# A change to a kernel

A Trainium2 kernel in Tile for eight cores. Each change is traced through the code before it is run; then its result is given, and at the end why.

## The inputs

From the reference program:

~~~python
kernel_name = 'mk_adaln_d1_jaxref_r8_2b9be3'
~~~

The reference program's inputs, by name, type and shape, before any split over the cores:

~~~text
L0_attn_x: bfloat16 [8, 512, 128]
L0_attn_Wq: bfloat16 [128, 128]
L0_attn_bq: bfloat16 [128]
L0_attn_Wk: bfloat16 [128, 128]
L0_attn_bk: bfloat16 [128]
L0_attn_Wv: bfloat16 [128, 128]
L0_attn_bv: bfloat16 [128]
L0_attn_Wp: bfloat16 [128, 128]
L0_attn_bp: bfloat16 [128]
L0_ffn_shared_gate: bfloat16 [256, 128]
L0_ffn_shared_up: bfloat16 [256, 128]
L0_ffn_shared_down: bfloat16 [128, 256]
L0_ffn_gate_w: bfloat16 [8, 128, 256]
L0_ffn_up_w: bfloat16 [8, 128, 256]
L0_ffn_down_w: bfloat16 [8, 256, 128]
L0_ffn_router_w: bfloat16 [8, 128]
L0_ffn_routing_bias: bfloat16 [8]
L0_c: bfloat16 [8, 128]
L0_wmod: bfloat16 [128, 768]
~~~

## The kernel

This version passes the check below.

~~~python
import numpy as np
import ml_dtypes
import concourse.bass as bass
import concourse.tile as tile
from concourse import mybir
BF = mybir.dt.bfloat16
FH = mybir.dt.float16
F32 = mybir.dt.float32
ALU = mybir.AluOpType
ACTF = mybir.ActivationFunctionType
ET = mybir.EngineType
AX = mybir.AxisListType
NH = 16
DH = 8
NE = 8
EPS = 1e-5
NC_ = 4
BANKS = {"S": 3, "y": 1, "m": 1, "P": 4, "sl": 4, "sk": 99}
def input_shard_spec():
    b = ("core_a", "core_b", "hbm")
    return {"L0_attn_x": (b, None, None), "L0_c": (b, None)}
def _consts():
    ident = np.eye(128, dtype=np.float32)
    hm = (np.arange(128)[:, None] // DH == np.arange(NH)[None, :]).astype(np.float32)
    iota = np.broadcast_to(np.arange(NE, dtype=np.float32)[None, :], (128, NE))
    b = np.concatenate([ident, hm, iota], axis=1).astype(ml_dtypes.bfloat16)
    return np.concatenate([ident.astype(np.float16).view(np.uint16), b.view(np.uint16)], axis=1).view(ml_dtypes.bfloat16)
LAT = {"T": 190.0, "A": 190.0, "V": 140.0, "G": 80.0, "D": 1800.0}
SAME = {"T": 0.0, "A": 120.0, "V": 130.0, "G": 60.0, "D": 0.0}
LOOK = {"V": 1200.0}
BOUND = 70.0
NWARM = 75
WSTEP = 107.0
XS = ("dma", "dma", "pe", "pe")
XE = ("V", "V", "V", "V")
HP_ = ("VGV", "VGV", "VVV", "VVV")
UM = ("VVV", "VVV", "AAA", "AAA")
SLACK = 60.0
class Buf:
    def __init__(self, tag, make):
        self.tag, self.make, self.users, self.t = tag, make, [], None
    def __getitem__(self, k):
        if self.t is None:
            self.t = self.make()
        return self.t[k]
class Plan:
    def __init__(self):
        self.ops = []
        self.lastw = {}
        self.readers = {}
    def op(self, e, dur, fn, r="", w="", p=0.0, bufs=(), at=0.0):
        o = dict(i=len(self.ops), w=w, e=e, dur=dur, fn=fn, p=p, bufs=list(bufs), at=at, deps=set())
        for n in r.split():
            assert n in self.lastw, n
            o["deps"].add(self.lastw[n])
            self.readers.setdefault(n, []).append(o["i"])
        for n in w.split():
            if n in self.lastw:
                o["deps"].add(self.lastw[n])
            o["deps"].update(x for x in self.readers.get(n, ()) if x != o["i"])
            self.lastw[n] = o["i"]
            self.readers[n] = []
        o["deps"].discard(o["i"])
        for b in o["bufs"]:
            b.users.append(o["i"])
        self.ops.append(o)
        return o
    def run(self, look=150.0):
        ops = self.ops
        n = len(ops)
        fin = [None] * n
        sta = [None] * n
        free = dict.fromkeys("TAVGD", 0.0)
        slots = {t: [0.0] * k for t, k in BANKS.items()}
        held = {}
        left = {}
        for o in ops:
            for b in o["bufs"]:
                left[id(b)] = len(b.users)
        todo = {e: [o for o in ops if o["e"] == e] for e in "TAVGD"}
        order = []
        def ready(o):
            t = o["at"]
            for d in o["deps"]:
                if fin[d] is None:
                    return None
                de = ops[d]["e"]
                t = max(t, fin[d] + (SAME[de] if de == o["e"] else LAT[de]))
            for b in o["bufs"]:
                if id(b) not in held:
                    if not slots[b.tag]:
                        return None
                    t = max(t, min(slots[b.tag]))
            return t
        while len(order) < n:
            best = None
            for e in "DTAVG":
                c = []
                for o in todo[e]:
                    t = ready(o)
                    if t is not None:
                        c.append((max(t, free[e]), o["p"], o["i"], o))
                if not c:
                    continue
                t0 = min(x[0] for x in c)
                c.sort(key=lambda z: (z[1], z[2]))
                x = next(z for z in c if z[0] <= t0 + look)
                if e in LOOK:
                    u = next((z for z in c if z[0] <= t0 + LOOK[e]), x)
                    if u[1] < -50000:
                        x = u
                for z in c:
                    if z[0] + (z[3]["dur"](z[0]) if callable(z[3]["dur"]) else z[3]["dur"]) <= x[0] + (SLACK if x[1] < -50000 else 0.0):
                        x = z
                        break
                if best is None or x[0] < best[0]:
                    best = x
            assert best is not None, "planner deadlock"
            t, _, _, o = best
            d = o["dur"](t) if callable(o["dur"]) else o["dur"]
            sta[o["i"]], fin[o["i"]] = t, t + d
            free[o["e"]] = t + d
            todo[o["e"]].remove(o)
            order.append(o)
            for b in o["bufs"]:
                if id(b) not in held:
                    s = min(slots[b.tag])
                    slots[b.tag].remove(s)
                    held[id(b)] = 0.0
                held[id(b)] = max(held[id(b)], t + d + LAT[o["e"]])
                left[id(b)] -= 1
                if left[id(b)] == 0:
                    slots[b.tag].append(held[id(b)])
        order.sort(key=lambda o: (sta[o["i"]], o["i"]))
        self.sta, self.fin = sta, fin
        return order
def mmc(n):
    return lambda t: n * (0.835 if t < 4930 else 0.425 if t < 8350 else 0.515)
def kernel(tc, ins, outs):
    nc = tc.nc
    out = outs[0]
    V, A, T, G, S = nc.vector, nc.scalar, nc.tensor, nc.gpsimd, nc.sync
    cst = nc.inline_tensor(_consts(), name="cst")
    pl = Plan()
    op = pl.op
    with (
        tc.sbuf_pool(name="w", bufs=1) as wp,
        tc.sbuf_pool(name="s", bufs=4) as sp,
        tc.sbuf_pool(name="pt", bufs=4) as pp,
        tc.tile_pool(name="dram", bufs=1, space=bass.MemoryType.DRAM) as dp,
        tc.psum_pool(name="ps", bufs=3) as ps,
        tc.psum_pool(name="ps1", bufs=1) as ps1,
    ):
        def sb(shape, dt, name):
            return wp.tile(shape, dt, name=name)
        x = sb([128, 4, 128], BF, "x")
        w4 = sb([128, 4, 128], BF, "w4")
        ct = sb([128, 1], BF, "ct")
        cs = sb([128, 280], BF, "cs")
        wmod = sb([128, 768], BF, "wmod")
        b4 = sb([128, 4], BF, "b4")
        bb = sb([128, 4], F32, "bb")
        rw = sb([8, 128], BF, "rw")
        rbb = sb([128, 8], BF, "rbb")
        gw = sb([128, 9, 256], BF, "gw")
        uw = sb([128, 9, 256], BF, "uw")
        dw = sb([128, 9, 2, 128], BF, "dw")
        sg = sb([128, 2, 128], BF, "sg")
        su = sb([128, 2, 128], BF, "su")
        sd = sb([128, 256], BF, "sd")
        mhalf = sb([128, 4], F32, "mhalf")
        eb = sb([128, 4], F32, "eb")
        onesh = sb([128, 128], FH, "onesh")
        vaug = sb([128, 4, NH, 9], FH, "vaug")
        identh = cs[:, 0:128].bitcast(FH)
        ident = cs[:, 128:256]
        hm = cs[:, 256:272]
        iota = cs[:, 272:280]
        every = [sb([128, 8, 128], BF, "every%d" % c) for c in range(NC_)]
        cc = []
        def ps_buf(tag, shape, dt, name):
            pool = ps if tag == "S" else ps1
            return Buf(tag, lambda: pool.tile(shape, dt, name=name, tag=tag))
        def load(eng, dst, src, name, at):
            op("D", 0.0, lambda: eng.dma_start(out=dst, in_=src), w=name, at=at, p=len(pl.ops))
        dmas = [
            (S, x[:], ins["L0_attn_x"][0].rearrange("(p j) c -> p j c", j=4), "x", 2230),
            (A, wmod[:], ins["L0_wmod"][:, :], "wmod", 3000),
            (S, ct[:], ins["L0_c"].rearrange("a k -> k a"), "ct", 3000),
            (A, cs[:], cst[:, :], "cs", 3350),
            (S, w4[:, 0], ins["L0_attn_Wq"][:, :], "wq", 3700),
            (S, w4[:, 1], ins["L0_attn_Wk"][:, :], "wk", 4050),
            (G, b4[:, 0:1], ins["L0_attn_bq"][:].unsqueeze(1), "bq", 3900),
            (G, b4[:, 1:2], ins["L0_attn_bk"][:].unsqueeze(1), "bk", 4050),
            (S, w4[:, 2], ins["L0_attn_Wv"][:, :], "wv", 4400),
            (S, w4[:, 3], ins["L0_attn_Wp"][:, :], "wp", 4800),
            (S, b4[:, 2:3], ins["L0_attn_bv"][:].unsqueeze(1), "bv", 5200),
            (S, b4[:, 3:4], ins["L0_attn_bp"][:].unsqueeze(1), "bp", 5600),
            (S, sg[:], ins["L0_ffn_shared_gate"].rearrange("(p i) h -> p i h", i=2), "sg", 6200),
            (S, su[:], ins["L0_ffn_shared_up"].rearrange("(p i) h -> p i h", i=2), "su", 6600),
            (S, sd[:], ins["L0_ffn_shared_down"][:, :], "sd", 7000),
            (S, rw[:], ins["L0_ffn_router_w"][:, :], "rw", 7400),
            (S, rbb[:], ins["L0_ffn_routing_bias"][:].partition_broadcast(128), "rbb", 7800),
            (S, gw[:, 0:8], ins["L0_ffn_gate_w"].rearrange("e h i -> h e i"), "gw", 9800),
            (S, uw[:, 0:8], ins["L0_ffn_up_w"].rearrange("e h i -> h e i"), "uw", 11400),
            (S, dw[:, 0:8], ins["L0_ffn_down_w"].rearrange("e (p i) h -> p e i h", i=2), "dw", 13000),
        ]
        for eng, dst, src, nm, at in dmas:
            eng.dma_start(out=dst, in_=src)
            op("D", 0.0, lambda: None, w=nm, at=at - 1800.0, p=-1e7)
        zz = sb([128, 128], BF, "zz")
        warm = ps_buf("y", [128, 128], F32, "warm")
        op("V", 40, lambda: V.memset(zz[:], 0.0), w="zz", at=300, p=-1e6)
        for i in range(NWARM):
            op("T", mmc(128), lambda: T.matmul(warm[:, 0:128], zz[:], zz[:], start=True, stop=True), r="zz", bufs=[warm], at=300 + WSTEP * i, p=1e9)
        P0 = -1000.0
        k_ = [P0]
        def nxt():
            k_[0] += 1
            return k_[0]
        e1 = sb([128, 1], F32, "e1")
        cT = sb([128, 2], BF, "cT")
        sw = sb([128, 4, 128], FH, "sw")
        al = sb([128, 4], F32, "al")
        wT = sb([128, 4, 128], FH, "wT")
        mod = sb([128, 6], F32, "mod")
        op("G", 31, lambda: G.memset(mhalf[:], -0.5), w="mhalf", at=2500, p=nxt())
        op("G", 31, lambda: G.memset(eb[:], float(np.exp(-1.0))), w="eb", at=2500, p=nxt())
        op("A", 94, lambda: A.activation(e1[:], ct[:], ACTF.Exp, scale=-1.0), r="ct", w="e1", p=nxt())
        st1 = sb([128, 4, 6], F32, "st1")
        mv1 = sb([128, 4, 2], F32, "mv1")
        rs1 = [sb([128, 2], F32, "rs1_%d" % g) for g in range(2)]
        for g in range(2):
            for j in (2 * g, 2 * g + 1):
                op("V", 202, lambda j=j: V.bn_stats(st1[:, j], x[:, j]), r="x", w="st1%d" % j, p=nxt())
            for j in (2 * g, 2 * g + 1):
                op("V", 75, lambda j=j: V.bn_aggr(mv1[:, j], st1[:, j]), r="st1%d" % j, w="mv1%d" % j, p=nxt())
            op("G", 175, lambda g=g: G.tensor_scalar(rs1[g][:], mv1[:, 2 * g : 2 * g + 2, 1], EPS, None, ALU.add), r="mv1%d mv1%d" % (2 * g, 2 * g + 1), w="rs1%d" % g, p=nxt())
            op("G", 664, lambda g=g: G.tensor_tensor(rs1[g][:], rs1[g][:], mhalf[:, 0:2], ALU.pow), r="mhalf", w="rs1%d" % g, p=nxt())
        op("V", 69, lambda: V.tensor_scalar(e1[:], e1[:], 1.0, None, ALU.add), w="e1", p=P0 - 10)
        op("V", 75, lambda: V.reciprocal(e1[:], e1[:]), w="e1", p=P0 - 9)
        op("V", 69, lambda: V.tensor_scalar(cT[:, 0:1], ct[:], e1[:], None, ALU.mult), r="ct e1", w="cT", p=P0 - 8)
        op("V", 69, lambda: V.scalar_tensor_tensor(cT[:, 1:2], ct[:], e1[:], cT[:, 0:1], ALU.mult, ALU.subtract), r="ct e1", w="cT", p=P0 - 7)
        for i, n_ in enumerate("qk"):
            op("A", 200, lambda i=i: A.activation(sw[:, i], w4[:, i], ACTF.Sign), r="w" + n_, w="sw" + n_, p=nxt())
        op("G", 125, lambda: G.tensor_copy(bb[:, 0:2], b4[:, 0:2]), r="bq bk", w="bbqk", p=nxt() + 1)
        op("V", 335, lambda: V.tensor_reduce(al[:, 0:2], w4[:, 0:2], AX.X, ALU.add, apply_absolute_value=True), r="wq wk", w="alqk", p=-900)
        op("V", 70, lambda: V.tensor_scalar(al[:, 0:2], al[:, 0:2], 1.0 / 128, None, ALU.mult), w="alqk", p=-900)
        wtp = ps_buf("S", [128, 4, 512], FH, "wtp")
        for i in range(2):
            op("T", mmc(128), lambda i=i: T.transpose(wtp[:, 0, i * 128 : (i + 1) * 128], sw[:, i], identh), r="sw%s cs" % "qk"[i], w="wtp%d" % i, bufs=[wtp], p=nxt())
        op("A", 264, lambda: A.copy(wT[:, 0:2].rearrange("p a b -> p (a b)"), wtp[:, 0, 0:256]), r="wtp0 wtp1", w="wTqk", bufs=[wtp], p=nxt())
        mps = ps_buf("S", [128, 2, 512], F32, "mps")
        def f_mps():
            for i in range(6):
                T.matmul(mps[:, 0, 2 * i : 2 * i + 2], wmod[:, i * 128 : (i + 1) * 128], cT[:], start=True, stop=True)
        op("T", 170, f_mps, r="cT wmod", w="mps", bufs=[mps], p=nxt())
        op("V", 77, lambda: V.tensor_reduce(mod[:], mps[:, 0, 0:12].rearrange("p (i z) -> p i z", z=2), AX.X, ALU.add), r="mps", w="mod", bufs=[mps], p=nxt())
        op("V", 70, lambda: V.tensor_scalar(mod[:, 1::3], mod[:, 1::3], 1.0, None, ALU.add), w="mod", p=nxt())
        op("A", 200, lambda: A.activation(sw[:, 2], w4[:, 2], ACTF.Sign), r="wv", w="swv", p=nxt())
        vtp = ps_buf("m", [128, 256], FH, "vtp")
        op("T", mmc(128), lambda: T.transpose(vtp[:, 0:128], sw[:, 2], identh), r="swv cs", w="vtp", bufs=[vtp], p=nxt())
        nm1 = sb([128, 1], F32, "nm1")
        op("V", 70, lambda: V.scalar_tensor_tensor(nm1[:], mv1[:, 3:4, 0], -1.0, rs1[1][:, 1:2], ALU.mult, ALU.mult), r="mv13 rs11", w="nm1", p=nxt())
        xn = [sb([128, 128], FH, "xn1_%d" % j) for j in range(4)]
        op("A", 387, lambda: A.activation(xn[3][:], x[:, 3], ACTF.Identity, scale=rs1[1][:, 1:2], bias=nm1[:]), r="x rs11 nm1", w="xn3", p=nxt())
        for j in range(3):
            op("V", 223, lambda j=j: V.tensor_scalar(xn[j][:], x[:, j], mv1[:, j, 0:1], rs1[j // 2][:, j % 2 : j % 2 + 1], ALU.subtract, ALU.mult),
               r="x mv1%d rs1%d" % (j, j // 2), w="xn%d" % j, p=nxt())
        op("A", 158, lambda: A.copy(wT[:, 2], vtp[:, 0:128]), r="vtp", w="wTv", bufs=[vtp], p=nxt() + 20)
        hTs = [sb([128, 256], FH, "hT%d" % i) for i in range(2)]
        tps = [ps_buf("S", [128, 2, 1024], FH, "tp1_%d" % i) for i in range(2)]
        def tpa(i):
            return tps[i][:, 0]
        for j in range(4):
            op("T", mmc(128), lambda j=j: T.transpose(tpa(j // 2)[:, (j % 2) * 128 : (j % 2) * 128 + 128], xn[j][:], identh),
               r="xn%d cs" % j, w="tp1%d" % j, bufs=[tps[j // 2]], p=nxt())
        op("V", 319, lambda: V.tensor_scalar(hTs[0][:], tpa(0)[:, 0:256], mod[:, 1:2], mod[:, 0:1], ALU.mult, ALU.add),
           r="tp10 tp11 mod", w="hT0", bufs=[tps[0]], p=nxt())
        op("A", 451, lambda: A.activation(hTs[1][:], tpa(1)[:, 0:256], ACTF.Identity, scale=mod[:, 1:2], bias=mod[:, 0:1]),
           r="tp12 tp13 mod", w="hT1", bufs=[tps[1]], p=nxt())
        q0 = sb([128, 128], FH, "q0")
        q1 = sb([128, 384], FH, "q1")
        ks = [sb([128, 256], FH, "k%d" % i) for i in range(2)]
        kp0 = ps_buf("S", [128, 2, 512], F32, "kp0")
        qp0 = ps_buf("S", [128, 2, 512], F32, "qp0")
        op("T", mmc(256), lambda: T.matmul(kp0[:, 0, 0:256], wT[:, 1], hTs[0][:], start=True, stop=True), r="wTqk hT0", w="kp0", bufs=[kp0], p=nxt())
        op("T", mmc(128), lambda: T.matmul(qp0[:, 0, 0:128], wT[:, 0], hTs[0][:, 0:128], start=True, stop=True), r="wTqk hT0", w="qp0", bufs=[qp0], p=nxt())
        op("A", 451, lambda: A.activation(ks[0][:], kp0[:, 0, 0:256], ACTF.Identity, scale=al[:, 1:2], bias=bb[:, 1:2]), r="kp0 alqk bbqk", w="k0", bufs=[kp0], p=nxt())
        op("V", 319, lambda: V.tensor_scalar(q0[:], qp0[:, 0, 0:128], al[:, 0:1], bb[:, 0:1], ALU.mult, ALU.add), r="qp0 alqk bbqk", w="q0", bufs=[qp0], p=nxt())
        kp1 = ps_buf("S", [128, 2, 512], F32, "kp1")
        qp1 = ps_buf("m", [128, 512], F32, "qp1")
        op("T", mmc(256), lambda: T.matmul(kp1[:, 0, 0:256], wT[:, 1], hTs[1][:], start=True, stop=True), r="wTqk hT1", w="kp1", bufs=[kp1], p=nxt())
        op("A", 451, lambda: A.activation(ks[1][:], kp1[:, 0, 0:256], ACTF.Identity, scale=al[:, 1:2], bias=bb[:, 1:2]), r="kp1 alqk bbqk", w="k1", bufs=[kp1], p=nxt())
        op("G", 283, lambda: G.memset(vaug[:, :, :, 8:9], 1.0), w="va0 va1", at=3000, p=nxt())
        op("G", 135, lambda: G.memset(onesh[:], 1.0), w="onesh", at=3000, p=nxt())
        vps = ps_buf("m", [128, 512], F32, "vps")
        def f_v(i):
            for s in (2 * i, 2 * i + 1):
                T.matmul(vps[:, s * 128 : (s + 1) * 128], hTs[s // 2][:, (s % 2) * 128 : (s % 2) * 128 + 128], wT[:, 2], start=True, stop=True)
        for i in range(2):
            op("T", mmc(256), lambda i=i: f_v(i), r="wTv hT%d" % i, w="vps%d" % i, bufs=[vps], p=500 + i)
        for i in range(2):
            op("V", 331, lambda i=i: V.tensor_copy(vaug[:, 2 * i : 2 * i + 2, :, 0:8], vps[:, i * 256 : (i + 1) * 256].rearrange("p (s h d) -> p s h d", s=2, h=NH)),
               r="vps0 vps1", w="va%d" % i, bufs=[vps], p=500 + i)
        def f_q1():
            T.matmul(qp1[:, 0:128], wT[:, 0], hTs[0][:, 128:256], start=True, stop=True)
            T.matmul(qp1[:, 128:384], wT[:, 0], hTs[1][:], start=True, stop=True)
        op("T", mmc(384), f_q1, r="wTqk hT0 hT1", w="qp1", bufs=[qp1], p=-100)
        op("V", 590, lambda: V.tensor_scalar(q1[:], qp1[:, 0:384], al[:, 0:1], bb[:, 0:1], ALU.mult, ALU.add), r="qp1 alqk bbqk", w="q1a q1b", bufs=[qp1], p=-440 + 45)
        qma = sb([128, NH, 128], FH, "qma")
        qmb = sb([128, NH, 384], FH, "qmb")
        for h in range(NH):
            op("V", 163, lambda h=h: V.tensor_scalar(qma[:, h], q0[:], hm[:, h : h + 1], None, ALU.mult), r="q0 cs", w="qa%d" % h, p=-450 + 10 * h if h < 4 else 10 * h)
        op("G", 2900, lambda: G.memset(qmb[:].bitcast(F32), 0.0), w=" ".join("qb%d" % h for h in range(NH)), at=2900, p=-600)
        for h in range(NH):
            op("D", 600, lambda h=h: S.dma_start(out=qmb[DH * h : DH * h + DH, h], in_=q1[DH * h : DH * h + DH, :]), r="q1a q1b", w="qb%d" % h, p=5000 + 10 * h)
        q2 = sb([128, 512], BF, "q2")
        k2 = sb([128, 512], BF, "k2")
        mx = sb([16, 2], F32, "mx")
        vb = sb([16, 1], F32, "vb")
        vbh = sb([16, 1], BF, "vbh")
        ones16 = sb([16, 128], BF, "ones16")
        unsafe = sb([128, 1], mybir.dt.int32, "unsafe")
        yfb = sb([128, 4, 128], FH, "yfb")
        FP = 6000.0
        op("G", 30, lambda: G.memset(ones16[:], 1.0), w="ones16", at=5000, p=FP)
        op("G", 240, lambda: G.memset(yfb[:].bitcast(F32), 0.0), w="yfb", at=5000, p=FP + 5)
        op("G", 380, lambda: G.tensor_tensor(q2[:, 0:128], q0[:], q0[:], ALU.mult), r="q0", w="q2a", p=FP)
        op("G", 1000, lambda: G.tensor_tensor(q2[:, 128:512], q1[:], q1[:], ALU.mult), r="q1a q1b", w="q2b", p=FP + 1)
        for i in range(2):
            op("G", 650, lambda i=i: G.tensor_tensor(k2[:, i * 256 : i * 256 + 256], ks[i][:], ks[i][:], ALU.mult), r="k%d" % i, w="k2%d" % i, p=FP)
        for i, (src, rr) in enumerate(((q2, "q2a q2b"), (k2, "k20 k21"))):
            nb = ps_buf("m", [128, 512], F32, "nb%d" % i)
            op("T", lambda t: 220 + mmc(512)(t), lambda src=src, nb=nb: T.matmul(nb[0:16, :], hm, src[:], start=True, stop=True), r="cs " + rr, w="nb%d" % i, bufs=[nb], p=FP)
            op("V", 602, lambda nb=nb, i=i: V.reduce_max(mx[:, i : i + 1], nb[0:16, :], AX.X), r="nb%d" % i, w="mx%d" % i, bufs=[nb], p=FP)
        op("V", 70, lambda: V.tensor_tensor(vb[:], mx[:, 0:1], mx[:, 1:2], ALU.mult), r="mx0 mx1", w="vb", p=FP)
        op("V", 70, lambda: V.tensor_scalar(vb[:], vb[:], 1.0 / (DH * BOUND * BOUND), None, ALU.mult), w="vb", p=FP)
        op("V", 70, lambda: V.tensor_tensor(vb[:], vb[:], vb[:], ALU.mult), w="vb", p=FP)
        op("V", 70, lambda: V.tensor_tensor(vbh[:], vb[:], vb[:], ALU.mult), r="vb", w="vbh", p=FP)
        nf = ps_buf("m", [128, 512], F32, "nf")
        op("T", 250, lambda: T.matmul(nf[:, 0:1], ones16[:], vbh[:], start=True, stop=True), r="ones16 vbh", w="nf", bufs=[nf], p=FP)
        ok = sb([128, 1], F32, "ok")
        op("V", 70, lambda: V.tensor_scalar(ok[:], nf[:, 0:1], 1.0, None, ALU.is_lt), r="nf", w="ok", bufs=[nf], p=FP)
        op("V", 70, lambda: V.tensor_scalar(unsafe[:], ok[:], -1.0, 1.0, ALU.mult, ALU.add), r="ok", w="unsafe", p=FP)
        def f_guard():
            rv = nc.values_load(unsafe[0:1, 0:1], min_val=0, max_val=1)
            with tc.If(rv > 0):
                for j in range(4):
                    with tc.For_i(0, NH) as h:
                        qh = sb([128, 128], FH, "fb_q%d" % j)
                        dd = sb([128, 512], F32, "fb_d%d" % j)
                        pt = sb([128, 512], FH, "fb_p%d" % j)
                        mr = sb([128, 2], F32, "fb_m%d" % j)
                        V.tensor_scalar(qh[:], q0[:] if j == 0 else q1[:, j * 128 - 128 : j * 128], hm[:, bass.ds(h, 1)], None, ALU.mult)
                        sp_ = ps1.tile([128, 512], F32, name="fb_s%d" % j, tag="m")
                        for i in range(2):
                            T.matmul(sp_[:, i * 256 : i * 256 + 256], qh[:], ks[i][:], start=True, stop=True)
                        V.reduce_max(mr[:, 0:1], sp_[:], AX.X)
                        V.tensor_scalar(dd[:], sp_[:], mr[:, 0:1], -(DH ** -0.5), ALU.subtract, ALU.mult)
                        G.tensor_tensor(dd[:], eb[:, 0:1].to_broadcast([128, 512]), dd[:], ALU.pow)
                        V.reduce_sum(mr[:, 1:2], dd[:], AX.X)
                        V.reciprocal(mr[:, 1:2], mr[:, 1:2])
                        V.tensor_scalar(pt[:], dd[:], mr[:, 1:2], None, ALU.mult)
                        tp_ = ps1.tile([128, 4, 256], FH, name="fb_t%d" % j, tag="m")
                        for i in range(4):
                            T.transpose(tp_[:, i, 0:128], pt[:, i * 128 : i * 128 + 128], identh)
                        p2 = sb([128, 4, 128], FH, "fb_pt%d" % j)
                        V.tensor_copy(p2[:], tp_[:, :, 0:128])
                        yp_ = ps1.tile([128, 512], F32, name="fb_y%d" % j, tag="m")
                        for i in range(4):
                            T.matmul(yp_[:, 0:8], p2[:, i], vaug[:, i, bass.ds(h, 1), 0:8].rearrange("p a d -> p (a d)"), start=(i == 0), stop=(i == 3))
                        V.tensor_copy(yfb[:, j, bass.ds(h * DH, DH)], yp_[:, 0:8])
        op("T", 500, lambda: None, r="unsafe", w="gT", p=FP)
        op("A", 100, lambda: None, r="unsafe", w="gA", p=FP)
        op("G", 500, lambda: None, r="unsafe", w="gG", p=FP)
        op("V", 500, f_guard, r="unsafe eb cs q0 q1a q1b k0 k1 va0 va1 gT gA gG", w="yfb", p=FP)
        LP = 1000.0
        gabp = sb([128, 2], F32, "gabp")
        dga = sb([128, 128], FH, "dga")
        dgb = sb([128, 128], FH, "dgb")
        s2 = sb([128, 2], F32, "s2")
        apg = sb([128, 1], F32, "apg")
        wpg = sb([128, 128], FH, "wpg")
        gbB = sb([128, 128], F32, "gbB")
        rwT = sb([128, 8], BF, "rwT")
        gg = mod[:, 2::3]
        op("V", 70, lambda: V.tensor_scalar(s2[:], gg, 0.0, 2.0, ALU.is_ge, ALU.mult), r="mod", w="s2", p=LP)
        gf = sb([128, 2], F32, "gf")
        op("V", 70, lambda: V.scalar_tensor_tensor(gf[:], gg, -1.0, gg, ALU.mult, ALU.max), r="mod", w="gf", p=LP)
        op("V", 70, lambda: V.tensor_scalar(gf[:], gf[:], 0.25, None, ALU.max), w="gf", p=LP)
        op("V", 70, lambda: V.scalar_tensor_tensor(gf[:], s2[:], -1.0, gf[:], ALU.add, ALU.mult), r="s2", w="gf", p=LP)
        op("V", 70, lambda: V.tensor_copy(bb[:, 2:4], b4[:, 2:4]), r="bv bp", w="bbvp", p=LP)
        op("V", 335, lambda: V.tensor_reduce(al[:, 2:4], w4[:, 2:4], AX.X, ALU.add, apply_absolute_value=True), r="wv wp", w="alvp", p=LP)
        op("V", 70, lambda: V.tensor_scalar(al[:, 2:4], al[:, 2:4], 1.0 / 128, None, ALU.mult), w="alvp", p=LP)
        op("V", 70, lambda: V.tensor_tensor(apg[:], al[:, 3:4], gf[:, 0:1], ALU.mult), r="alvp gf", w="apg", p=LP)
        op("A", 200, lambda: A.activation(sw[:, 3], w4[:, 3], ACTF.Sign), r="wp", w="swp", p=-600)
        op("V", 163, lambda: V.tensor_scalar(wpg[:], sw[:, 3], apg[:], None, ALU.mult), r="swp apg", w="wpg", p=LP)
        op("V", 70, lambda: V.tensor_tensor(gabp[:, 0:1], gf[:, 0:1], bb[:, 3:4], ALU.mult), r="gf bbvp", w="gabp0", p=LP)
        op("V", 70, lambda: V.tensor_copy(gabp[:, 1:2], gf[:, 1:2]), r="gf", w="gabp1", p=LP - 1)
        op("V", 163, lambda: V.tensor_scalar(dgb[:], identh, gabp[:, 1:2], None, ALU.mult), r="gabp1 cs", w="dgb", p=LP - 1)
        op("V", 163, lambda: V.tensor_scalar(dga[:], identh, gabp[:, 0:1], None, ALU.mult), r="gabp0 cs", w="dga", p=LP)
        t2 = ps_buf("m", [128, 128], F32, "t2")
        op("T", mmc(128), lambda: T.matmul(t2[:, 0:128], onesh[:], dgb[:], start=True, stop=True), r="onesh dgb", w="t2", bufs=[t2], p=LP - 1)
        op("V", 198, lambda: V.tensor_copy(gbB[:], t2[:, 0:128]), r="t2", w="gbB", bufs=[t2], p=LP)
        t3 = ps_buf("m", [128, 1024], BF, "t3")
        def f_t3(i):
            T.transpose(t3[:, i * 128 : (i + 1) * 128], sg[:, i], ident)
            T.transpose(t3[:, 256 + i * 128 : 256 + (i + 1) * 128], su[:, i], ident)
            T.transpose(t3[:, 512 + i * 128 : 512 + (i + 1) * 128], sd[:, i::2], ident)
            if i == 1:
                T.transpose(t3[:, 768:776], rw[:], ident[0:8, 0:8])
        for i in range(2):
            op("T", mmc(384 + 100 * i), lambda i=i: f_t3(i), r="sg su sd rw cs", w="t3", bufs=[t3], p=LP + 1)
        op("V", 198, lambda: V.tensor_copy(dw[:, 8].rearrange("p i h -> p (i h)"), t3[:, 512:768]), r="t3", w="dw8", bufs=[t3], p=LP + 2)
        op("V", 198, lambda: V.tensor_copy(gw[:, 8], t3[:, 0:256]), r="t3", w="gw8", bufs=[t3], p=LP + 3)
        op("V", 198, lambda: V.tensor_copy(uw[:, 8], t3[:, 256:512]), r="t3", w="uw8", bufs=[t3], p=LP + 3)
        op("V", 70, lambda: V.tensor_copy(rwT[:], t3[:, 768:776]), r="t3", w="rwT", bufs=[t3], p=LP + 3)
        t1 = ps_buf("m", [128, 256], FH, "t1")
        op("T", mmc(128), lambda: T.transpose(t1[:, 0:128], wpg[:], identh), r="wpg cs", w="t1", bufs=[t1], p=LP + 4)
        op("V", 192, lambda: V.tensor_scalar(wT[:, 3], t1[:, 0:128], al[:, 2:3], None, ALU.mult), r="t1 alvp", w="wTp", bufs=[t1], p=LP + 4)
        op("V", 192, lambda: V.scalar_tensor_tensor(dga[:], t1[:, 0:128], bb[:, 2:3], dga[:], ALU.mult, ALU.add), r="t1 bbvp", w="dga", bufs=[t1], p=LP + 4)
        for e in (8, 0, 1, 2, 3, 4, 5, 6, 7):
            op("G", 625, lambda e=e: G.tensor_tensor(dw[:, e], dw[:, e], gbB[:].unsqueeze(1).to_broadcast([128, 2, 128]), ALU.mult),
               r="gbB dw" if e < 8 else "gbB", w="dw8" if e == 8 else "dw_%d" % e, p=20000 + e)
        scale = DH ** -0.5
        HP = 4
        def attention(c, base):
            yb = ps_buf("y", [128, NH, 9], F32, "y%d" % c)
            for hg in range(NH // HP):
                for s2 in range(2):
                    t = hg * 2 + s2
                    p = base + 1000 * t
                    Sb = ps_buf("S", [128, 2, 512], F32, "S%d_%d" % (c, t))
                    Pb = Buf("P", lambda c=c: pp.tile([128, 2, HP, 128], BF, name="P"))
                    def f_s(Sb=Sb, hg=hg, s2=s2):
                        q_ = (qma if c == 0 else qmb)[:, HP * hg : HP * hg + HP]
                        if c:
                            q_ = q_[:, :, (c - 1) * 128 : c * 128]
                        for b in range(2):
                            T.matmul(Sb[:, b].rearrange("p (h t) -> p h t", h=HP), ks[s2][:, b * 128 : b * 128 + 128], q_, start=True, stop=True)
                    def f_e(Sb=Sb, Pb=Pb):
                        A.activation(Pb[:].rearrange("p a b c -> p (a b c)"), Sb[:].rearrange("p a b -> p (a b)"), ACTF.Exp, scale=scale)
                    def f_av(Pb=Pb, hg=hg, s2=s2):
                        for b in range(2):
                            for i in range(HP):
                                T.matmul(
                                    yb[:, HP * hg + i],
                                    Pb[:, b, i],
                                    vaug[:, 2 * s2 + b, HP * hg + i],
                                    start=(hg == 0 and s2 == 0 and b == 0 and i == 0),
                                    stop=(hg == NH // HP - 1 and s2 == 1 and b == 1 and i == HP - 1),
                                    skip_group_check=True,
                                )
                    qs_ = " ".join("q%s%d" % ("a" if c == 0 else "b", HP * hg + i) for i in range(HP))
                    tk = "%d_%d" % (c, t)
                    op("T", mmc(1024), f_s, r="k%d %s" % (s2, qs_), w="S" + tk, bufs=[Sb], p=p)
                    op("A", 904, f_e, r="S" + tk, w="P" + tk, bufs=[Sb, Pb], p=p)
                    op("T", 205, f_av, r="P%s va%d" % (tk, s2), w="y%d" % c, bufs=[Pb, yb], p=p + 500)
            return yb
        def post(c, yb, p):
            ys = sb([128, NH], F32, "ysum%d" % c)
            yn = sb([128, 128], FH, "yn%d" % c)
            C = str(c)
            mt = "y" if c == NC_ - 1 else "m"
            op("V", 170, lambda: V.reciprocal(ys[:], yb[:, :, 8]), r="y" + C, w="ys" + C, bufs=[yb], p=p)
            op("V", 202, lambda: V.tensor_tensor(yn[:].rearrange("p (h d) -> p h d", h=NH), yb[:, :, 0:8], ys[:].unsqueeze(2).to_broadcast([128, NH, 8]), ALU.mult),
               r="ys%s y%s" % (C, C), w="yn" + C, bufs=[yb], p=p)
            op("V", 190, lambda: V.copy_predicated(yn[:], unsafe[:].to_broadcast([128, 128]), yfb[:, c]), r="unsafe yfb", w="yn" + C, p=p)
            ytp = ps_buf(mt, [128, 256], FH, "ytp" + C)
            yT = sb([128, 128], FH, "yT" + C)
            op("T", mmc(128), lambda: T.transpose(ytp[:, 0:128], yn[:], identh), r="yn%s cs" % C, w="ytp" + C, bufs=[ytp], p=p)
            op("V", 131, lambda: V.tensor_copy(yT[:], ytp[:, 0:128]), r="ytp" + C, w="yT" + C, bufs=[ytp], p=p)
            pps = ps_buf(mt, [128, 128], F32, "pps" + C)
            def f_p():
                T.matmul(pps[:, 0:128], ident, x[:, c], start=True, stop=False)
                T.matmul(pps[:, 0:128], onesh[:], dga[:], start=False, stop=False)
                T.matmul(pps[:, 0:128], yT[:], wT[:, 3], start=False, stop=True)
            op("T", mmc(384), f_p, r="yT%s x onesh dga wTp cs" % C, w="pps" + C, bufs=[pps], p=p)
            xc = sb([128, 128], F32, "xc_" + C)
            st = sb([128, 6], F32, "st2" + C)
            mv = sb([128, 2], F32, "mv2" + C)
            rs = sb([128, 1], F32, "rs2" + C)
            op("V", 198, lambda: V.bn_stats(st[:], pps[:, 0:128]), r="pps" + C, w="st" + C, bufs=[pps], p=p)
            op("V", 75, lambda: V.bn_aggr(mv[:], st[:]), r="st" + C, w="mv" + C, p=p)
            op("V", 70, lambda: V.tensor_scalar(rs[:], mv[:, 1:2], EPS, None, ALU.add), r="mv" + C, w="rs" + C, p=p)
            op("G", 505, lambda: G.tensor_tensor(rs[:], rs[:], mhalf[:, 0:1], ALU.pow), r="mhalf", w="rs" + C, p=p)
            x2 = sb([128, 128], FH, "x2_" + C)
            op("V", 192, lambda: V.tensor_scalar(xc[:], pps[:, 0:128], mv[:, 0:1], None, ALU.subtract), r="pps%s mv%s" % (C, C), w="xc" + C, bufs=[pps], p=p)
            op("V", 130, lambda: V.tensor_scalar(x2[:], xc[:], rs[:], None, ALU.mult), r="xc%s rs%s" % (C, C), w="x2" + C, p=p)
            tp = ps_buf(mt, [128, 256], FH, "tp2" + C)
            h2 = sb([128, 128], FH, "h2T" + C)
            op("T", mmc(128), lambda: T.transpose(tp[:, 0:128], x2[:], identh), r="x2%s cs" % C, w="tp" + C, bufs=[tp], p=p)
            op("V", 252, lambda: V.tensor_scalar(h2[:], tp[:, 0:128], mod[:, 4:5], mod[:, 3:4], ALU.mult, ALU.add), r="tp%s mod" % C, w="h2" + C, bufs=[tp], p=p)
            lps = ps_buf(mt, [128, 128], F32, "lps" + C)
            op("T", 30, lambda: T.matmul(lps[:, 0:8], h2[:], rwT[:], start=True, stop=True), r="h2%s rwT" % C, w="lps" + C, bufs=[lps], p=p)
            lg = sb([128, 8], F32, "lg" + C)
            m8 = sb([128, 8], F32, "m8" + C)
            i8 = sb([128, 8], mybir.dt.uint32, "i8" + C)
            i2 = sb([128, 2], F32, "i2" + C)
            ex = sb([128, 2], F32, "ex" + C)
            sm = sb([128, 1], F32, "sm" + C)
            mn = sb([128, 1], F32, "mn" + C)
            w0 = sb([128, 8], FH, "w0" + C)
            w1 = sb([128, 8], FH, "w1" + C)
            op("V", 77, lambda: V.tensor_tensor(lg[:], lps[:, 0:8], rbb[:], ALU.add), r="lps%s rbb" % C, w="lg" + C, bufs=[lps], p=p)
            op("V", 77, lambda: V.max(m8[:], lg[:]), r="lg" + C, w="m8" + C, p=p)
            op("G", 670, lambda: G.tensor_tensor(ex[:], eb[:, 0:2], m8[:, 0:2], ALU.pow), r="eb m8" + C, w="ex" + C, p=p)
            op("V", 77, lambda: V.max_index(i8[:], m8[:], lg[:]), r="m8%s lg%s" % (C, C), w="i8" + C, p=p + 1)
            op("V", 70, lambda: V.tensor_copy(i2[:], i8[:, 0:2]), r="i8" + C, w="i2" + C, p=p + 1)
            op("V", 131, lambda: V.tensor_scalar(w1[:], iota, i2[:, 1:2], None, ALU.is_equal), r="cs i2" + C, w="w1" + C, p=p + 1)
            op("V", 138, lambda: V.scalar_tensor_tensor(w0[:], iota, i2[:, 0:1], w1[:], ALU.is_equal, ALU.subtract), r="cs i2%s w1%s" % (C, C), w="w0" + C, p=p + 1)
            op("V", 75, lambda: V.scalar_tensor_tensor(sm[:], ex[:, 0:1], 2.0, ex[:, 1:2], ALU.add, ALU.add), r="ex" + C, w="sm" + C, p=p)
            op("V", 75, lambda: V.reciprocal(sm[:], sm[:]), w="sm" + C, p=p)
            op("V", 75, lambda: V.scalar_tensor_tensor(mn[:], ex[:, 1:2], 1.0, sm[:], ALU.add, ALU.mult), r="ex%s sm%s" % (C, C), w="mn" + C, p=p)
            op("V", 138, lambda: V.scalar_tensor_tensor(w0[:], w0[:], mn[:], w1[:], ALU.mult, ALU.add), r="mn%s w1%s" % (C, C), w="w0" + C, p=p)
            xs = sb([128, 8, 128], BF, "xs" + C)
            if XS[c] == "pe":
                bps = ps_buf("S", [128, 8, 128], F32, "bps" + C)
                def f_b(g):
                    for i in range(4):
                        e = g * 4 + i
                        T.matmul(bps[:, e], w0[:, e : e + 1].to_broadcast([128, 128]), identh, start=True, stop=True)
                for g in range(2):
                    op("T", mmc(512), lambda g=g: f_b(g), r="cs w0" + C, w="bps%s%d" % (C, g), bufs=[bps], p=p)
                for g in range(2):
                    op("V", 602, lambda g=g: V.tensor_tensor(xs[:, 4 * g : 4 * g + 4], bps[:, 4 * g : 4 * g + 4], h2[:].unsqueeze(1).to_broadcast([128, 4, 128]), ALU.mult),
                       r="bps%s%d h2%s" % (C, g, C), w="xs%s%d" % (C, g), bufs=[bps], p=p + g)
            else:
                wtb = ps_buf(mt, [128, 256], FH, "wtb" + C)
                wt = sb([8, 128], BF, "wt" + C)
                wB = sb([128, 8, 128], BF, "wB" + C)
                wd = dp.tile([8, 128], BF, name="wd" + C)
                op("T", 60, lambda: T.transpose(wtb[0:8, 0:128], w0[:], identh), r="cs w0" + C, w="wtb" + C, bufs=[wtb], p=p)
                op("V", 131, lambda: V.tensor_copy(wt[:], wtb[0:8, 0:128]), r="wtb" + C, w="wt" + C, bufs=[wtb], p=p)
                op("D", 600, lambda: S.dma_start(out=wd[:, :], in_=wt[:]), r="wt" + C, w="wd" + C, p=0)
                op("D", 1400, lambda: S.dma_start(out=wB[:], in_=wd[:, :].partition_broadcast(128)), r="wd" + C, w="wB" + C, p=0)
                for g in range(2):
                    if XE[c] == "V":
                        op("V", 335, lambda g=g: V.tensor_tensor(xs[:, 4 * g : 4 * g + 4], wB[:, 4 * g : 4 * g + 4], h2[:].unsqueeze(1).to_broadcast([128, 4, 128]), ALU.mult),
                           r="wB%s h2%s" % (C, C), w="xs%s%d" % (C, g), p=p + 3000 + g)
                    else:
                        ts = ["xs%s%d_%d" % (C, g, k) for k in range(2)]
                        for k in range(2):
                            e = 4 * g + 2 * k
                            op("G", 640, lambda e=e: G.tensor_tensor(xs[:, e : e + 2], wB[:, e : e + 2], h2[:].unsqueeze(1).to_broadcast([128, 2, 128]), ALU.mult),
                               r="wB%s h2%s" % (C, C), w=ts[k], p=p + 3000 + g)
                        op("D", 0, lambda: None, r=" ".join(ts), w="xs%s%d" % (C, g), at=-9e9, p=-1e9)
            return (xc, mv), h2, xs
        def ffn(c, x1, h2, xs, p):
            C = str(c)
            last = c == NC_ - 1
            groups = ((8,), (0, 1, 2, 3), (4, 5, 6, 7))
            hd = sb([128, 9, 2, 128], BF, "hd" + C)
            us = sb([128, 9, 2, 128], BF, "us" + C)
            fin = "P%d_7" % (NC_ - 1)
            o = 0
            hdt = []
            for u, es in enumerate(groups):
                m = len(es)
                w = m * 256
                pu = p + 20 * u
                tk = "%s%d" % (C, u)
                def f_mm(dst, wt, rhs, es=es):
                    for a, e in enumerate(es):
                        for i in range(2):
                            T.matmul(dst()[:, a, i], wt[:, 8, i * 128 : (i + 1) * 128] if e == 8 else wt[:, e, i::2], rhs(e), start=True, stop=True)
                def buf(nm, m=m, tk=tk):
                    return ps_buf("S", [128, 4, 2, 128], F32, nm + "p" + tk)
                def flat(a, m=m):
                    return a[:, 0:m].rearrange("p a i t -> p (a i t)")
                hsl = lambda t, o=o, m=m: t[:, o : o + m].rearrange("p a i t -> p (a i t)")
                o += m
                xr = "" if es[0] == 8 else "xs%s%d" % (C, u - 1)
                ub = buf("U")
                um = UM[c][u]
                op("T", mmc(w), lambda ub=ub, f_mm=f_mm: f_mm(lambda: ub[:], uw, lambda e: h2[:] if e == 8 else xs[:, e]),
                   r="h2%s uw uw8 %s%s" % (C, xr, " useq" if um == "V" else " " + fin), w="U" + tk, bufs=[ub], p=pu + (PU if um == "V" else 0))
                if um == "V":
                    op("V", 68 + 1.042 * w, lambda ub=ub, flat=flat, hsl=hsl: V.tensor_copy(hsl(us), flat(ub[:])), r="U" + tk, w="us%s useq" % tk, bufs=[ub], p=pu + PU)
                elif um == "A":
                    op("A", 52 + 0.833 * w, lambda ub=ub, flat=flat, hsl=hsl: A.copy(hsl(us), flat(ub[:])), r="U" + tk, w="us" + tk, bufs=[ub], p=pu + 1e6 + 10)
                gb = buf("G")
                if c < 2:
                    slt = sb([128, w], BF, "sl" + tk)
                    slb = Buf("sk", lambda slt=slt: slt)
                else:
                    slb = Buf("sl", lambda: sp.tile([128, 1024], BF, name="sl"))
                op("T", mmc(w), lambda gb=gb, f_mm=f_mm: f_mm(lambda: gb[:], gw, lambda e: h2[:]),
                   r="h2%s gw gw8 S%d_7" % (C, NC_ - 1), w="G" + tk, bufs=[gb], p=pu + 1e5)
                op("A", 52 + 0.833 * w, lambda gb=gb, w=w, slb=slb, flat=flat: A.activation(slb[:, 0:w], flat(gb[:]), ACTF.Silu),
                   r="G%s %s tl" % (tk, fin), w="sl" + tk, bufs=[gb, slb], p=pu + 1e6)
                pool = HP_[c][u] == "G"
                if pool:
                    hts = ["hd%s_%d" % (tk, e) for e in range(m)]
                else:
                    hts = ["hd" + tk]
                hdt.append(" ".join(hts))
                for e in range(m) if pool else ():
                    op("G", 640, lambda e=e, slb=slb, o=o, m=m: G.tensor_tensor(
                        hd[:, o - m + e].rearrange("p i t -> p (i t)"), us[:, o - m + e].rearrange("p i t -> p (i t)"), slb[:, e * 256 : e * 256 + 256], ALU.mult),
                       r="us%s sl%s" % (tk, tk), w="hd%s_%d" % (tk, e), bufs=[slb], p=pu)
                if not pool:
                    if um == "X":
                        op("V", 68 + 1.042 * w, lambda w=w, slb=slb, hsl=hsl, ub=ub, flat=flat: V.tensor_tensor(hsl(hd), flat(ub[:]), slb[:, 0:w], ALU.mult),
                           r="U%s sl%s" % (tk, tk), w="hd" + tk, bufs=[slb, ub], p=pu)
                    else:
                        op("V", 68 + 0.521 * w, lambda w=w, slb=slb, hsl=hsl: V.tensor_tensor(hsl(hd), hsl(us), slb[:, 0:w], ALU.mult),
                           r="us%s sl%s" % (tk, tk), w="hd" + tk, bufs=[slb], p=pu)
            acc = ps_buf("m", [128, 512], F32, "acc" + C)
            def f_d(u, es):
                q = 0 if u == 0 else 1 if u == 1 else 5
                for a, e in enumerate(es):
                    for i in range(2):
                        T.matmul(acc[:, 0:128], hd[:, q + a, i], dw[:, e, i], start=(e == 8 and i == 0), stop=(e == 7 and i == 1), skip_group_check=True)
            for u, es in enumerate(groups):
                dr = " ".join("dw8" if e == 8 else "dw_%d" % e for e in es)
                allhd = hdt[u] if last else " ".join(hdt)
                op("T", mmc(len(es) * 256), lambda u=u, es=es: f_d(u, es), r="%s %s" % (allhd, dr), w="acc" + C, bufs=[acc], p=p + 200)
            ob = sb([128, 128], BF, "ob" + C)
            op("V", 205, lambda: V.scalar_tensor_tensor(ob[:], acc[:, 0:128], x1[1][:, 0:1], x1[0][:], ALU.add, ALU.add), r="acc%s xc%s mv%s" % (C, C, C), w="ob" + C, bufs=[acc], p=p)
            def f_out():
                inc = cc[0].remote_dma_broadcast_einops(every[c][:], ob[:], remote_sem=cc[0].sems[c], repeat="R p f -> S p R f")
                cc[0].wait_inc(cc[0].sems[c], inc, acquire=[every[c][:]])
                S.dma_start(out=out.rearrange("b (p j) c -> p b j c", j=4)[:, :, c], in_=every[c][:])
            op("G", 300, f_out, r="ob" + C, w="out" + C, p=p)
        PU = 0.0
        op("D", 0, lambda: None, w="useq")
        PRI = {"att": lambda c: 8000.0 * c + 1000, "post": lambda c: -90000.0 + 100 * c, "ffn": lambda c: 500.0 + 8000 * c}
        ybs = [attention(c, PRI["att"](c)) for c in range(NC_)]
        op("A", 1283, lambda: None, r="P%d_7" % (NC_ - 1), w="tl", p=-1e6)
        for c in range(NC_):
            f = post(c, ybs[c], PRI["post"](c))
            ffn(c, *f, PRI["ffn"](c))
        seq = pl.run()
        with tc.collective(replica_groups=[list(range(8))], shared_outs=[t[:] for t in every], sems=NC_) as ccx:
            cc.append(ccx)
            with tc.manual_schedule(engines={ET.Activation, ET.DVE, ET.Pool, ET.PE}):
                for o in seq:
                    o["fn"]()
~~~

## The check

Each version is built for the chip and then run in the instruction-level simulator with its race detector on. The run must end, and the outputs must be finite and agree with the reference within bounds. A version can fail by a data race, a semaphore race, a deadlock, NaN or inf, wrong values, a read of memory that it has not written, or a refusal by the build. The simulator fills memory that was never written with NaN and refuses most reads of bytes that still belong to an earlier tile. Tile gives a tile its slot at its first write; tiles of one tag take their slots in the order in which the code first writes them, while other ready work may be reordered; a deadlock over slots is found when the kernel is built.

## Change 1, to the kernel above

~~~diff
--- before.py
+++ after.py
@@ -27,7 +27,7 @@
     return np.concatenate([ident.astype(np.float16).view(np.uint16), b.view(np.uint16)], axis=1).view(ml_dtypes.bfloat16)
 LAT = {"T": 190.0, "A": 190.0, "V": 140.0, "G": 80.0, "D": 1800.0}
 SAME = {"T": 0.0, "A": 120.0, "V": 130.0, "G": 60.0, "D": 0.0}
-LOOK = {"V": 1200.0}
+LOOK = {"V": 400.0}
 BOUND = 70.0
 NWARM = 75
 WSTEP = 107.0
@@ -239,8 +239,8 @@
             op("G", 664, lambda g=g: G.tensor_tensor(rs1[g][:], rs1[g][:], mhalf[:, 0:2], ALU.pow), r="mhalf", w="rs1%d" % g, p=nxt())
         op("V", 69, lambda: V.tensor_scalar(e1[:], e1[:], 1.0, None, ALU.add), w="e1", p=P0 - 10)
         op("V", 75, lambda: V.reciprocal(e1[:], e1[:]), w="e1", p=P0 - 9)
-        op("V", 69, lambda: V.tensor_scalar(cT[:, 0:1], ct[:], e1[:], None, ALU.mult), r="ct e1", w="cT", p=P0 - 8)
-        op("V", 69, lambda: V.scalar_tensor_tensor(cT[:, 1:2], ct[:], e1[:], cT[:, 0:1], ALU.mult, ALU.subtract), r="ct e1", w="cT", p=P0 - 7)
+        op("V", 130, lambda: V.tensor_scalar(cT[:, 0:1], ct[:], e1[:], None, ALU.mult), r="ct e1", w="cT", p=P0 - 8)
+        op("V", 130, lambda: V.scalar_tensor_tensor(cT[:, 1:2], ct[:], e1[:], cT[:, 0:1], ALU.mult, ALU.subtract), r="ct e1", w="cT", p=P0 - 7)
         for i, n_ in enumerate("qk"):
             op("A", 200, lambda i=i: A.activation(sw[:, i], w4[:, i], ACTF.Sign), r="w" + n_, w="sw" + n_, p=nxt())
         op("G", 125, lambda: G.tensor_copy(bb[:, 0:2], b4[:, 0:2]), r="bq bk", w="bbqk", p=nxt() + 1)
@@ -323,14 +323,14 @@
         ones16 = sb([16, 128], BF, "ones16")
         unsafe = sb([128, 1], mybir.dt.int32, "unsafe")
         yfb = sb([128, 4, 128], FH, "yfb")
-        FP = 6000.0
-        op("G", 30, lambda: G.memset(ones16[:], 1.0), w="ones16", at=5000, p=FP)
+        FP = 900.0
+        op("G", 135, lambda: G.memset(ones16[:], 1.0), w="ones16", at=5000, p=FP)
         op("G", 240, lambda: G.memset(yfb[:].bitcast(F32), 0.0), w="yfb", at=5000, p=FP + 5)
         op("G", 380, lambda: G.tensor_tensor(q2[:, 0:128], q0[:], q0[:], ALU.mult), r="q0", w="q2a", p=FP)
-        op("G", 1000, lambda: G.tensor_tensor(q2[:, 128:512], q1[:], q1[:], ALU.mult), r="q1a q1b", w="q2b", p=FP + 1)
+        op("V", 268, lambda: V.tensor_tensor(q2[:, 128:512], q1[:], q1[:], ALU.mult), r="q1a q1b", w="q2b", p=FP + 1)
         for i in range(2):
             op("G", 650, lambda i=i: G.tensor_tensor(k2[:, i * 256 : i * 256 + 256], ks[i][:], ks[i][:], ALU.mult), r="k%d" % i, w="k2%d" % i, p=FP)
-        for i, (src, rr) in enumerate(((q2, "q2a q2b"), (k2, "k20 k21"))):
+        for i, (src, rr) in enumerate(((k2, "k20 k21"), (q2, "q2a q2b"))):
             nb = ps_buf("m", [128, 512], F32, "nb%d" % i)
             op("T", lambda t: 220 + mmc(512)(t), lambda src=src, nb=nb: T.matmul(nb[0:16, :], hm, src[:], start=True, stop=True), r="cs " + rr, w="nb%d" % i, bufs=[nb], p=FP)
             op("V", 602, lambda nb=nb, i=i: V.reduce_max(mx[:, i : i + 1], nb[0:16, :], AX.X), r="nb%d" % i, w="mx%d" % i, bufs=[nb], p=FP)
@@ -343,6 +343,7 @@
         ok = sb([128, 1], F32, "ok")
         op("V", 70, lambda: V.tensor_scalar(ok[:], nf[:, 0:1], 1.0, None, ALU.is_lt), r="nf", w="ok", bufs=[nf], p=FP)
         op("V", 70, lambda: V.tensor_scalar(unsafe[:], ok[:], -1.0, 1.0, ALU.mult, ALU.add), r="ok", w="unsafe", p=FP)
+        fbt = ps_buf("m", [128, 512], F32, "fbt")
         def f_guard():
             rv = nc.values_load(unsafe[0:1, 0:1], min_val=0, max_val=1)
             with tc.If(rv > 0):
@@ -353,7 +354,7 @@
                         pt = sb([128, 512], FH, "fb_p%d" % j)
                         mr = sb([128, 2], F32, "fb_m%d" % j)
                         V.tensor_scalar(qh[:], q0[:] if j == 0 else q1[:, j * 128 - 128 : j * 128], hm[:, bass.ds(h, 1)], None, ALU.mult)
-                        sp_ = ps1.tile([128, 512], F32, name="fb_s%d" % j, tag="m")
+                        sp_ = fbt[:, :]
                         for i in range(2):
                             T.matmul(sp_[:, i * 256 : i * 256 + 256], qh[:], ks[i][:], start=True, stop=True)
                         V.reduce_max(mr[:, 0:1], sp_[:], AX.X)
@@ -362,19 +363,19 @@
                         V.reduce_sum(mr[:, 1:2], dd[:], AX.X)
                         V.reciprocal(mr[:, 1:2], mr[:, 1:2])
                         V.tensor_scalar(pt[:], dd[:], mr[:, 1:2], None, ALU.mult)
-                        tp_ = ps1.tile([128, 4, 256], FH, name="fb_t%d" % j, tag="m")
+                        tp_ = fbt[:, :].bitcast(FH).rearrange("p (a b) -> p a b", a=4)
                         for i in range(4):
                             T.transpose(tp_[:, i, 0:128], pt[:, i * 128 : i * 128 + 128], identh)
                         p2 = sb([128, 4, 128], FH, "fb_pt%d" % j)
                         V.tensor_copy(p2[:], tp_[:, :, 0:128])
-                        yp_ = ps1.tile([128, 512], F32, name="fb_y%d" % j, tag="m")
+                        yp_ = fbt[:, :]
                         for i in range(4):
                             T.matmul(yp_[:, 0:8], p2[:, i], vaug[:, i, bass.ds(h, 1), 0:8].rearrange("p a d -> p (a d)"), start=(i == 0), stop=(i == 3))
                         V.tensor_copy(yfb[:, j, bass.ds(h * DH, DH)], yp_[:, 0:8])
         op("T", 500, lambda: None, r="unsafe", w="gT", p=FP)
         op("A", 100, lambda: None, r="unsafe", w="gA", p=FP)
         op("G", 500, lambda: None, r="unsafe", w="gG", p=FP)
-        op("V", 500, f_guard, r="unsafe eb cs q0 q1a q1b k0 k1 va0 va1 gT gA gG", w="yfb", p=FP)
+        op("V", 500, f_guard, r="unsafe eb cs q0 q1a q1b k0 k1 va0 va1 gT gA gG", w="yfb", bufs=[fbt], p=FP)
         LP = 1000.0
         gabp = sb([128, 2], F32, "gabp")
         dga = sb([128, 128], FH, "dga")
@@ -486,8 +487,8 @@
             op("V", 70, lambda: V.tensor_scalar(rs[:], mv[:, 1:2], EPS, None, ALU.add), r="mv" + C, w="rs" + C, p=p)
             op("G", 505, lambda: G.tensor_tensor(rs[:], rs[:], mhalf[:, 0:1], ALU.pow), r="mhalf", w="rs" + C, p=p)
             x2 = sb([128, 128], FH, "x2_" + C)
-            op("V", 192, lambda: V.tensor_scalar(xc[:], pps[:, 0:128], mv[:, 0:1], None, ALU.subtract), r="pps%s mv%s" % (C, C), w="xc" + C, bufs=[pps], p=p)
-            op("V", 130, lambda: V.tensor_scalar(x2[:], xc[:], rs[:], None, ALU.mult), r="xc%s rs%s" % (C, C), w="x2" + C, p=p)
+            op("V", 258, lambda: V.tensor_scalar(xc[:], pps[:, 0:128], mv[:, 0:1], None, ALU.subtract), r="pps%s mv%s" % (C, C), w="xc" + C, bufs=[pps], p=p)
+            op("V", 196, lambda: V.tensor_scalar(x2[:], xc[:], rs[:], None, ALU.mult), r="xc%s rs%s" % (C, C), w="x2" + C, p=p)
             tp = ps_buf(mt, [128, 256], FH, "tp2" + C)
             h2 = sb([128, 128], FH, "h2T" + C)
             op("T", mmc(128), lambda: T.transpose(tp[:, 0:128], x2[:], identh), r="x2%s cs" % C, w="tp" + C, bufs=[tp], p=p)
@@ -618,7 +619,7 @@
                 allhd = hdt[u] if last else " ".join(hdt)
                 op("T", mmc(len(es) * 256), lambda u=u, es=es: f_d(u, es), r="%s %s" % (allhd, dr), w="acc" + C, bufs=[acc], p=p + 200)
             ob = sb([128, 128], BF, "ob" + C)
-            op("V", 205, lambda: V.scalar_tensor_tensor(ob[:], acc[:, 0:128], x1[1][:, 0:1], x1[0][:], ALU.add, ALU.add), r="acc%s xc%s mv%s" % (C, C, C), w="ob" + C, bufs=[acc], p=p)
+            op("V", 263, lambda: V.scalar_tensor_tensor(ob[:], acc[:, 0:128], x1[1][:, 0:1], x1[0][:], ALU.add, ALU.add), r="acc%s xc%s mv%s" % (C, C, C), w="ob" + C, bufs=[acc], p=p)
             def f_out():
                 inc = cc[0].remote_dma_broadcast_einops(every[c][:], ob[:], remote_sem=cc[0].sems[c], repeat="R p f -> S p R f")
                 cc[0].wait_inc(cc[0].sems[c], inc, acquire=[every[c][:]])
~~~

### Trace

1. Hunks in the diff's order.
   - `LOOK` for V goes from 1200 to 400: planner order only.
   - Durations of the two `cT` ops go from 69 to 130: planner only.
   - `FP` goes from 6000 to 900: priority of the softmax-bound chain. The `ones16` duration changes.
   - `q2[:, 128:512]` moves from G to V.
   - The norm loop takes (k2, q2) instead of (q2, k2): tag "m" tiles `nb0`, `nb1` and columns of `mx`.
   - New `fbt = ps_buf("m", [128, 512], F32, "fbt")` replaces twelve traced tiles (`fb_s`, `fb_t`, `fb_y`, four each). Two views are plain; one is bitcast to fp16.
   - The `f_guard` op gains `bufs=[fbt]`.
   - Durations of `xc`, `x2` and `ob` change: planner only.

2. Durations and `LOOK`. Does any operand, dependency set or slot count depend on them? `run` uses `LOOK` only to choose among ops for which `ready` returns a time; `dur` serves that choice and also sets the times in `fin`, `free` and `held`. `ready` returns None while a dependency has no `fin`. The emitted order sorts by `sta`, and a dependent starts at `fin[d]` plus a nonnegative term, with ties going to the lower index. Every emission order therefore remains a topological one. Within it, Tile derives the waits from the traced accesses.

3. `q2b` on V. `V.tensor_tensor(q2[:, 128:512], q1[:], q1[:], ALU.mult)` has fp16 SBUF inputs [128, 384] and a BF SBUF output [128, 384]. Both inputs start at partition 0, so the different-quadrant case that the Trainium skill describes for VectorE does not arise. `q1a q1b` are written by the V op on `qp1`; the same-engine read-after-write is a traced dependency, which Tile orders. G still writes `q2[:, 0:128]`, a disjoint range. The matmul for q2 reads both under `q2a q2b`. Closed.

4. Swapped norms. Trip i=0: src=k2, `nb0`, `mx[:, 0:1]`. Trip i=1: src=q2, `nb1`, `mx[:, 1:2]`. `vb` is `mx[:, 0:1] * mx[:, 1:2]`, which is symmetric. `src` and `nb` are bound as lambda defaults. No value changes.

5. `FP = 900`. Can the guard run before its operands? Its r list is `unsafe eb cs q0 q1a q1b k0 k1 va0 va1 gT gA gG`. The body reads `q0`, `q1`, `hm` and `identh` (cs), `ks[0..1]`, `vaug` and `eb`, and writes `yfb`. Each name has an earlier writer in op order: `va0 va1` covers both the memset of column 8 and the copies. `w="yfb"` also depends on the memset at `FP + 5`, so the zero fill is emitted before it. The chain's own work, `vb`, `vbh`, `nf`, `ok` and `unsafe`, keeps its dependencies. `copy_predicated` in every `post` reads `unsafe yfb`, whose last writer is the guard. Zeros are present when the branch is not taken.

6. Planner slots on "m" (one slot). Could an earlier guard meet another held m tile? Before the change, the guard's m tiles were unknown to the planner; now `ready` requires a free m slot for `fbt`. Its one user releases the slot at once, so `fbt` never waits while holding it. The next m buffer gets `t >= held`, which is guard start + 500 + 140, and is emitted after the guard. Earlier m holders have all users planned before the slot returns. Thus the written order is X's last use, `fbt`'s first write, `fbt`'s last use, next tile. No inversion exists in the single slot.

7. Could another m holder stall forever with the new priorities? `nb0` is held by a T op, then `reduce_max`; `nb1` likewise, and `nf` by a T op, then the `tensor_scalar` that writes `ok`. `qp1` goes T then V, needing `alqk bbqk`, which do not use m. `vps` needs `wTv`, whose m tile `vtp` must come first: T reads `wTv` before taking `vps`, so that is already satisfied for i=0, and i=1 needs only `hT1`, which uses S. `t1`'s later users need `alvp`, `bbvp` and `dga`, none behind m. `t3`'s users need nothing further. `acc` for c<3 waits for all `hd` before taking the slot. `acc3` takes m after its first group, but post 3 uses tag "y", and its remaining `hd` and `dw_` need S, sl, V, A and G. It could precede another chunk's m use, yet nothing of chunk 3's remaining work depends on that m use. No cycle.

8. S, P, sl and y users keep their op lists. S holders are drained by a V or A op whose other inputs (`tl`, P3_7) need no new S slot, since the G matmul already reads `S3_7`.

9. `fbt` in the loops. `fbt[:, :]` first calls `make()` inside the `For_i` for j=0; the same tile then serves j=1..3. Per trip: two matmuls fill columns 0:256 and 256:512 with start=True, 512 fp32 = 2048 bytes, one bank. `reduce_max` and the subtract read all 512. Then the bitcast gives 1024 fp16, split as [4, 256]; transposes write `[:, i, 0:128]`, and `p2` copies exactly those columns. Then `yp_[:, 0:8]` is started at i=0 and ends at i=3, and V copies 8 columns. Trips h=0, 7 and 15 are identical.

10. Is one region reused without order? Within a trip, the transposes need `pt`, which needs `dd`, which read the scores; the value matmuls need `p2`, which read the transposes. The write after read is additionally a traced access on one tile. Across trips the default back edge is a full barrier. First use in j=0 with later use in j=1..3 stays inside one `tc.If`; each loop writes before it reads. Whether the builder objects to a tile first written in one loop body and used in the next is not in the printed lines. No printed rule forbids it.

11. has_written: by the Trainium skill, a 2-byte transpose clears the bank's bits and overwrites, and a start matmul overwrites, so no stale sum enters. PSUM footprint: 3 × 2 banks for S plus y and m is 8; `fbt` fills the same 2 KiB slot. SBUF does not grow.

12. Weighing: no certain fault was found. The riskiest new access is `fbt` shared by four loops in the single m slot, closed by `bufs=[fbt]` for outside users and by the full write at the start of every trip. The residual doubt is a builder refusal or slot deadlock from the loop-crossing tile. The forecast is a pass.

Verdict before the run: it passes the check (chance of passing: 77 in 100).

### Result

The version passed the check.

## Why change 1 passed

A near version deadlocked:

~~~text
concourse.bass_interp.DeadlockException: Deadlock detected!
Tile fb_s0_663 (needed by I-645, BassTileConditionalBlock from kernel.py::348) is waiting for a slot of tag 'm' of pool 'ps1' (bufs=1); all of that tag's slots are held by t3_622.
If the tiles on a line above must be live at the same time, raise bufs= for their tag or give some of them another tag.
Core 0, ins I-802, InstMatmult from kernel.py::447 deadlocked waiting for instruction I-645, BassTileConditionalBlock from kernel.py::348 to start in instruction I-802
Core 0, ins I-803, InstMatmult from kernel.py::447 deadlocked waiting for instruction I-802, InstMatmult from kernel.py::447 to start in instruction I-803
[cut]
~~~

From that version to this one (the hunks that bear on the fault; 7 others are left out):

~~~diff
--- before.py
+++ after.py
@@ -344,4 +344,5 @@
         op("V", 70, lambda: V.tensor_scalar(ok[:], nf[:, 0:1], 1.0, None, ALU.is_lt), r="nf", w="ok", bufs=[nf], p=FP)
         op("V", 70, lambda: V.tensor_scalar(unsafe[:], ok[:], -1.0, 1.0, ALU.mult, ALU.add), r="ok", w="unsafe", p=FP)
+        fbt = ps_buf("m", [128, 512], F32, "fbt")
         def f_guard():
             rv = nc.values_load(unsafe[0:1, 0:1], min_val=0, max_val=1)
@@ -354,5 +355,5 @@
                         mr = sb([128, 2], F32, "fb_m%d" % j)
                         V.tensor_scalar(qh[:], q0[:] if j == 0 else q1[:, j * 128 - 128 : j * 128], hm[:, bass.ds(h, 1)], None, ALU.mult)
-                        sp_ = ps1.tile([128, 512], F32, name="fb_s%d" % j, tag="m")
+                        sp_ = fbt[:, :]
                         for i in range(2):
                             T.matmul(sp_[:, i * 256 : i * 256 + 256], qh[:], ks[i][:], start=True, stop=True)
@@ -363,10 +364,10 @@
                         V.reciprocal(mr[:, 1:2], mr[:, 1:2])
                         V.tensor_scalar(pt[:], dd[:], mr[:, 1:2], None, ALU.mult)
-                        tp_ = ps1.tile([128, 4, 256], FH, name="fb_t%d" % j, tag="m")
+                        tp_ = fbt[:, :].bitcast(FH).rearrange("p (a b) -> p a b", a=4)
                         for i in range(4):
                             T.transpose(tp_[:, i, 0:128], pt[:, i * 128 : i * 128 + 128], identh)
                         p2 = sb([128, 4, 128], FH, "fb_pt%d" % j)
                         V.tensor_copy(p2[:], tp_[:, :, 0:128])
-                        yp_ = ps1.tile([128, 512], F32, name="fb_y%d" % j, tag="m")
+                        yp_ = fbt[:, :]
                         for i in range(4):
                             T.matmul(yp_[:, 0:8], p2[:, i], vaug[:, i, bass.ds(h, 1), 0:8].rearrange("p a d -> p (a d)"), start=(i == 0), stop=(i == 3))
@@ -375,5 +376,5 @@
         op("A", 100, lambda: None, r="unsafe", w="gA", p=FP)
         op("G", 500, lambda: None, r="unsafe", w="gG", p=FP)
-        op("V", 500, f_guard, r="unsafe eb cs q0 q1a q1b k0 k1 va0 va1 gT gA gG", w="yfb", p=FP)
+        op("V", 500, f_guard, r="unsafe eb cs q0 q1a q1b k0 k1 va0 va1 gT gA gG", w="yfb", bufs=[fbt], p=FP)
         LP = 1000.0
         gabp = sb([128, 2], F32, "gabp")
~~~

The risk sits in the single-slot tag `m` (`BANKS` gives it 1). The deciding rule comes from the code and the message: engines follow the order that `run` emits, so every `m` tile must be visible to the planner, or a tile's last use can be emitted after another tile has begun waiting for its slot.

The printed hunks do not show the near version's `FP`. They do show that its `f_guard` takes its tiles itself with `ps1.tile(..., tag="m")`, while its op carries no `bufs`. The planner therefore placed the guard while `t3` still owned the slot. The message says so: `fb_s0_663`, needed by I-645, waits for a slot held by `t3_622`, and matmul I-802 waits for I-645 to start. Likely I-802 stands between the guard and `t3`'s remaining work; the message does not name that link.

Here `fbt = ps_buf("m", ...)` and `bufs=[fbt]` make `ready` demand a free `m` slot. Once `t3` holds the slot, the guard cannot be planned before the last user of `t3`, and after the guard the next `m` tile starts no earlier than guard start + 500 + 140. All twelve former tiles become views of one. Each trip rewrites what it reads, and Tile orders the accesses.

The opening kernel has the same unlisted tiles with `FP = 6000.0`; that later priority likely put the guard where `m` was free.

On a chip. No chip run of this version is shown, and a pass in the simulator leaves that open.

The trace in hindsight. The forecast was right. Step 6 decided it: it saw that the planner did not know the guard's `m` tiles before, and that `ready` now needs a free slot for `fbt`, whose one user returns it at guard start + 500 + 140. Steps 9 and 10 close the sharing within the loops: twelve tiles become one 2048-byte bank, written before each read.

Step 8 is too general: the ops that drain the `tp1` tiles also read `mod`, whose producer reads `mps`, a tile that takes an S slot. Those lines did not change, and no fault followed. Step 10 left open whether a tile first written in one loop body may serve the next; the pass settles that for the build, and so settles the residual doubt repeated in step 12. Whether the simulator run entered the `tc.If` branch is not shown. The trace named no definite second fault.

To carry over. When a hand planner fixes the emission order and an op's priority moves, check that every tile the op allocates in a single-slot tag that other tiles share is listed in its `bufs`; a tile taken inside the callback and not listed there is invisible to the planner and can wait on a slot whose holder finishes later in the order.
